# A change to a kernel

A Trainium2 kernel in raw Bass. Each change is traced through the code before it is run; then its result is given, and at the end why.

## The inputs

From the reference program:

~~~python
kernel_name = 'mk_sandwich_d1_jaxref_r8_cba5d4'
~~~

The reference program's inputs, by name, type and shape:

~~~text
L0_attn_x: float32 [16, 256, 256]
L0_attn_Wq_w: float32 [256, 256]
L0_attn_Wdkv_w: float32 [64, 256]
L0_attn_Wuk_w: float32 [256, 64]
L0_attn_Wuv_w: float32 [256, 64]
L0_attn_Wo_w: float32 [256, 256]
L0_ffn_router_w: float32 [256, 8]
L0_ffn_gate_up_w: float32 [8, 256, 256]
L0_ffn_down_w: float32 [8, 128, 256]
L0_ffn_shared_gate_w: float32 [256, 128]
L0_ffn_shared_up_w: float32 [256, 128]
L0_ffn_shared_down_w: float32 [128, 256]
~~~

## The kernel

This version passes the check below. Parts that the changes do not touch are left out, as marked.

~~~python
import concourse.bass as bass
from concourse import mybir
from contextlib import ExitStack
def sandwich_block_kernel(
    nc: bass.Bass,
    x: bass.AP,
    w_q: bass.AP,
    w_dkv: bass.AP,
    w_uk: bass.AP,
    w_uv: bass.AP,
    w_o: bass.AP,
    router_w: bass.AP,
# ... lines 13 to 18 left out
):
# ... lines 20 to 28 left out
    P = 128
    BATCH, T, C = x.shape
    NL = w_dkv.shape[0]
    HEADS = 16
    HS = C // HEADS
    TT = T // P
    CT = C // P
    HM = HEADS // CT
    EXPERTS, _, GU = gate_up_w.shape
    I = GU // 2
# ... lines 39 to 41 left out
    SCALE = float(HS) ** -0.5
    SHARED = EXPERTS
    NE = EXPERTS + 1
    GW = GU + EXPERTS
# ... lines 46 to 48 left out
    RING = 4
    Q_PARTS = [0, 0, 1, 1, 0, 2]
    K_PARTS = [0, 1, 0, 1, 2, 0]
    SROWS = HS * len(Q_PARTS)
    MROWS = 2
    UNIT = 2 * T + 2 * P
    UNITS = HEADS // 2
    GROUPS = HEADS // 4
    FILLS = 3 * GROUPS
    x_tok = x.rearrange("b (t p) c -> b p t c", p=P)
# ... lines 59 to 69 left out
    with ctx:
# ... lines 71 to 74 left out
        def sem(name):
            return ctx.enter_context(nc.semaphore(name))
        ident = sb("ident", [P, P])
        identb = sb("identb", [P, P], bf16)
        maskq = sb("maskq", [P, P], bf16)
        maskk = sb("maskk", [P, P], bf16)
        neg_half = sb("neg_half", [P, TT])
        gu_hi = sb("gu_hi", [P, NE, CT, GW], f32r)
        gu_lo = sb("gu_lo", [P, NE, CT, GW], f32r)
        dn_hi = sb("dn_hi", [P, NE, C], f32r)
        dn_lo = sb("dn_lo", [P, NE, C], f32r)
        ctx1 = ExitStack()
        def sb1(name, shape, dt=fp32):
# ... lines 88 to 93 stand in the diff
        st1 = sb1("st1", [P, TT, 6])
        mv1 = sb1("mv1", [P, TT, 2])
        rs1 = sb1("rs1", [P, TT])
        xt_hi = sb1("xt_hi", [P, CT, T], f32r)
        xt_lo = sb1("xt_lo", [P, CT, T], f32r)
        q_part = sb1("q_part", [P, 3, CT, T], bf16)
        k_part = sb1("k_part", [P, 3, CT, T], bf16)
        q_rest = sb1("q_rest", [P, CT, T])
        k_rest = sb1("k_rest", [P, CT, T])
        q_stack = sb1("q_stack", [P, 3, HEADS, T], bf16)
        k_stack = sb1("k_stack", [P, 3, HEADS, T], bf16)
        v_sb = sb1("v_sb", [P, 3, TT, HEADS, 32])
        rowmax = sb1("rowmax", [P, TT, HEADS])
        m_part = sb1("m_part", [HEADS, MROWS, T], bf16)
        prob_t = sb1("prob_t", [P, 4, UNIT])
        yt_sb = sb1("yt_sb", [P, 3, GROUPS, T])
        inv = sb1("inv", [P, TT, HEADS])
        y_sb = sb1("y_sb", [P, TT, C])
        sty = sb1("sty", [P, TT, 6])
        mvy = sb1("mvy", [P, TT, 2])
        rsy = sb1("rsy", [P, TT])
        x1_sb = sb1("x1_sb", [P, TT, C])
        st2 = sb1("st2", [P, TT, 6])
# ... lines 117 to 128 stand in the diff
        bn1_done = sem("bn1_done")
        stats1 = sem("stats1")
        veps1 = sem("veps1")
        rstd1 = sem("rstd1")
        xn_ready = sem("xn_ready")
        xt_done = sem("xt_done")
        xt_hi_ready = sem("xt_hi_ready")
        xt_lo_ready = sem("xt_lo_ready")
# ... lines 137 to 166 left out
        veps2 = sem("veps2")
        rstd2 = sem("rstd2")
        x1_stored = sem("x1_stored")
        xn2_stored = sem("xn2_stored")
        xn2_ready = sem("xn2_ready")
        third_stacked = sem("third_stacked")
        QD = 16 * (len(Q_PARTS) - 1)
        MD = 16 * MROWS
# ... lines 175 to 234 stand in the diff
                            last = nc.tensor.transpose(pt[n][:, ct * C + rt * P:ct * C + (rt + 1) * P],
                                                       raw[:, rt, ct * P:(ct + 1) * P], ident[:])
                last.then_inc(prep_pe, 1)
                for ct in range(CT):
                    last = nc.tensor.matmul(pt[2][0:NL, 0:C], wuk_raw[:, ct, :], wq_raw[:, ct, :],
                                            start=(ct == 0), stop=(ct == CT - 1))
                last.then_inc(prep_pe, 1)
                pe.wait_ge(prep_copied, 1)
                for ct in range(CT):
                    last = nc.tensor.matmul(pt[3][0:NL, 0:C], wuv_raw[:, ct, :], wo_t[:, ct, :],
                                            start=(ct == 0), stop=(ct == CT - 1))
                last.then_inc(prep_pe, 1)
                pe.wait_ge(prep_copied, 3)
                for n, eff in ((4, keff_t), (5, veff)):
                    for ct in range(CT):
                        last = nc.tensor.matmul(pt[n][:, ct * C:(ct + 1) * C], wdkv_raw[:, ct * P:(ct + 1) * P],
                                                eff[:], start=True, stop=True)
                last.then_inc(prep_pe, 1)
            @block.scalar
            def _(act):
                act.wait_ge(prep_pe, 1)
                nc.scalar.copy(wo_t[:], pt[1][:].rearrange("p (t n) -> p t n", t=CT)).then_inc(prep_copied, 1)
                act.wait_ge(prep_pe, 2)
# ... lines 258 to 303 stand in the diff
        w_ps = ctx1.enter_context(nc.psum_tensor("w_ps", [P, 512], fp32))
        w_half = w_ps[:, :].rearrange("p (t n) -> p t n", t=2)
        BODY = 3
        FIRST = 2
        LAST = FIRST + (BATCH - 3 - FIRST) // BODY * BODY - 1
        turns = [0]
        def steps_of(eng, step):
            for b in range(-3, FIRST):
# ... lines 312 to 318 left out
        def loads_of(b, k):
            return (b + 3) // 3 + 1 if isinstance(b, int) else turns[0] + ((k + 3) // 3 + 1)
        def present(b):
            return lambda lag: not isinstance(b, int) or 0 <= b + lag < BATCH
        def wait(eng, semaphore, value):
            if not isinstance(value, int) or value > 0:
                eng.wait_ge(semaphore, value)
        passed = sem("passed")
        def wait_apart(eng, semaphore, value):
            wait(eng, semaphore, value)
            if not isinstance(value, int):
# ... lines 330 to 335 stand in the diff
                stack, part, parts, stacked = ((q_stack, q_part, Q_PARTS, q_stacked), (k_stack, k_part, K_PARTS, k_stacked))[n]
                if which == 2:
                    stacked = third_stacked
                for r in range(len(parts)):
                    if parts[r] == which:
                        eng.dma_start(stack[r * HS:(r + 1) * HS, k % 3, :, :], part[:, which]).then_inc(stacked, 16)
            @block.sync
# ... lines 343 to 349 stand in the diff
                        wait_apart(sp, x1_ready, b - 1)
                        sp.dma_start(xr[:], x_tok[b - 2]).then_inc(xr_loaded, 16)
                    if on(2):
                        wait_apart(sp, st_done, b * UNITS)
                        for which, part_ready in enumerate((qk_p0, qk_p1)):
                            for n in range(2):
                                wait_apart(sp, part_ready, (b + 2) * 2 + n + 1)
                                stack_part(sp, k + 2, n, which)
                    if on(-2):
                        wait_apart(sp, x1_ready, b)
                        sp.dma_start(x1_tok[b - 2], x1_sb[:]).then_inc(x1_stored, 16)
                    if on(1):
                        wait_apart(sp, m_ready, b + 2)
                        for r in range(MROWS):
                            sp.dma_start(q_stack[SROWS + r:SROWS + r + 1, (k + 1) % 3, :, :],
                                         m_part[:, r, :]).then_inc(m_stacked, 16)
                    if on(-2):
                        wait_apart(sp, xn2_ready, b - 1)
                        sp.dma_start(xn2_tok[b - 2], xn2_sb[:]).then_inc(xn2_stored, 16)
                steps_of(sp, step)
                sp.wait_ge(x1_stored, 16 * (BATCH + 1))
                sp.wait_ge(xn2_stored, 16 * (BATCH + 1))
            @block.tensor
            def _(pe):
                def s_fill(b, k, f):
# ... lines 375 to 380 left out
                    qs, ks = q_stack[0:SROWS, k % 3], k_stack[0:SROWS, k % 3]
                    bank = s_ps[f % 2]
                    for j in range(2 if part < 2 else 4):
                        h = 4 * g + (2 * part + j if part < 2 else j)
                        qt, width = (1, T) if part < 2 else (0, P)
                        o = bank[:, j * width:(j + 1) * width]
# ... lines 387 to 389 left out
                def st_unit(b, k, u):
                    wait(pe, p_ready, b * UNITS + u - 1)
                    qs, ks = q_stack[0:SROWS + MROWS, k % 3], k_stack[0:SROWS + MROWS, k % 3]
                    bank = st_ps[u % 2]
# ... lines 394 to 401 left out
                def pv_group(b, k, g):
                    wait(pe, p_ready, b * UNITS + 2 * g + 2)
# ... lines 404 to 420 left out
                def step(b, k):
# ... lines 422 to 428 left out
                    for u in range(UNITS):
# ... lines 430 to 447 left out
                        if on(2) and u == 0:
                            take_w(xt_lo_ready, b + 3)
                            wait(pe, xn_ready, b + 3)
                            for c in range(CT):
                                for t in range(TT):
                                    last = nc.tensor.transpose(w_half[:, c, t * P:(t + 1) * P],
                                                               xn[:, t, c * P:(c + 1) * P], ident[:])
                            last.then_inc(xt_done, 1)
                        if on(2) and u in (1, 2):
                            n = u - 1
                            w = ((wq_hi, wq_lo), (wk_hi, wk_lo))[n]
# ... lines 459 to 463 left out
                        if on(2) and u == 3:
                            take_w(v_ready, b + 3)
                            for t in range(TT):
                                last = project(w_half[:, t, :],
                                               lambda a, c: xt[a[0]][:, c, t * P:(t + 1) * P],
                                               lambda a, c: (wv_hi, wv_lo)[a[1]][:, c, :])
                            last.then_inc(v_done, 1)
                        if on(-1) and u in (5, 6):
# ... lines 472 to 474 left out
                            for g in range(GROUPS):
                                last = nc.tensor.transpose(w_ps[:, g * P:(g + 1) * P],
                                                           yt_sb[:, (k - 1) % 3, g, t * P:(t + 1) * P], ident[:])
# ... lines 478 to 482 left out
            @block.scalar
            def _(act):
                def step(b, k):
                    on = present(b)
                    def copy_group(bb, kk, g):
                        wait(act, pv_done, bb * GROUPS + g + 1)
                        nc.scalar.copy(yt_sb[:, kk % 3, g, :], pv_ps[:, 0:T]).then_inc(yt_ready, 1)
                    def second_part(n):
# ... lines 491 to 496 stand in the diff
                            nc.scalar.activation(prob_t[:, u % 4, :], st_ps[u % 2][:, 0:UNIT], ACT.Exp,
                                                 scale=SCALE).then_inc(p_ready, 1)
                        if on(-1) and u == 0:
                            copy_group(b - 1, k - 1, GROUPS - 1)
                        if on(0) and u in (2, 4, 6):
                            copy_group(b, k, u // 2 - 1)
                        if on(2) and u == 0:
                            wait(act, xt_done, b + 3)
                            nc.scalar.copy(xt_hi[:], w_half).then_inc(xt_hi_ready, 1)
                        if on(2) and u in (1, 2):
                            n = u - 1
                            wait(act, qk_done, (b + 2) * 2 + n + 1)
                            wait(act, (q_stacked, k_stacked)[n], (b + 2) * QD)
                            wait(act, third_stacked, (b + 2) * 32)
                            nc.scalar.copy((q_part, k_part)[n][:, 0], w_half).then_inc(qk_p0, 1)
                        if on(2) and u == 2:
                            second_part(0)
                        if on(2) and u == 3:
                            second_part(1)
                            wait(act, v_done, b + 3)
                            wait(act, pv_done, b * GROUPS)
                            for t in range(TT):
                                last = nc.scalar.copy(v_sb[:, (k + 2) % 3, t, :, 0:HS],
                                                      w_half[:, t, :].rearrange("p (h d) -> p h d", h=HEADS))
                            last.then_inc(v_ready, 1)
                steps_of(act, step)
            @block.vector
            def _(dve):
                def step(b, k):
                    on = present(b)
                    def stats(src, st, mv, count, bn_done, done):
                        for t in range(TT):
                            nc.vector.bn_stats(st[:, t, :], src[:, t, :]).then_inc(bn_done, 1)
# ... lines 530 to 532 left out
                    def normalise(dst, src, mv, rs):
# ... lines 534 to 547 left out
                    for u in range(UNITS):
# ... lines 549 to 552 left out
                        if on(2) and u == 0:
                            wait(dve, xt_hi_ready, b + 3)
                            nc.vector.tensor_tensor(xt_lo[:], w_half, xt_hi[:].bitcast(fp32), ALU.subtract).then_inc(xt_lo_ready, 1)
# ... lines 556 to 558 left out
                        if on(2) and u in (1, 2):
# ... lines 560 to 562 left out
                            nc.vector.tensor_tensor((q_rest, k_rest)[n][:], w_half, (q_part, k_part)[n][:, 0],
                                                    ALU.subtract).then_inc(qk_rest, 1)
# ... lines 565 to 570 left out
                        if on(-1) and u in (5, 6):
# ... lines 572 to 578 left out
                            nc.vector.tensor_tensor(y_sb[:, t, :].rearrange("p (h d) -> p h d", d=HS), heads[:, :, 0:HS],
                                                    inv[:, t, :].unsqueeze(2).to_broadcast([P, HEADS, HS]),
                                                    ALU.mult).then_inc(y_ready, 1)
                            if t == 1:
                                wait(dve, y_ready, b * TT)
                                stats(y_sb, sty, mvy, b - 1, bny_done, statsy)
                        if on(1) and u == 4:
                            wait(dve, mt_done, b + 2)
                            wait(dve, m_stacked, (b + 1) * MD)
                            nc.vector.tensor_copy(m_part[:, 0, :], w_ps[0:HEADS, 0:T]).then_inc(m_chain, 1)
# ... lines 589 to 594 stand in the diff
                            normalise(xn2_sb, x1_sb, mv2, rs2).then_inc(xn2_ready, 1)
                        if on(3) and u == 5:
                            wait(dve, x_loaded[k % 3], loads_of(b, k) * 16)
                            stats(xa[:, k % 3], st1, mv1, b + 3, bn1_done, stats1)
                        if on(3) and u == 7:
                            wait(dve, rstd1, b + 4)
                            wait(dve, xt_done, b + 3)
                            normalise(xn, xa[:, k % 3], mv1, rs1).then_inc(xn_ready, 1)
                steps_of(dve, step)
            @block.gpsimd
            def _(pool):
# ... lines 606 to 612 left out
                def step(b, k):
                    on = present(b)
                    if on(-2):
                        wait_apart(pool, lny, b - 1)
                        wait_apart(pool, xr_loaded, 16 * (b - 1))
                        wait_apart(pool, x1_stored, 16 * (b - 1))
                        wait_apart(pool, xn2_stored, 16 * (b - 1))
                        nc.gpsimd.tensor_tensor(x1_sb[:], y_sb[:], xr[:], ALU.add).then_inc(x1_ready, 1)
                    if on(2):
                        for n, (part, rest, stacked) in enumerate(((q_part, q_rest, q_stacked), (k_part, k_rest, k_stacked))):
                            wait_apart(pool, qk_p1, (b + 2) * 2 + n + 1)
                            nc.gpsimd.tensor_tensor(part[:, 2], rest[:], part[:, 1], ALU.subtract).then_inc(qk_p2, 1)
                            if n == 0:
                                wait_apart(pool, st_done, b * UNITS)
                            wait_apart(pool, qk_p2, (b + 2) * 2 + n + 1)
                            stack_part(pool, k + 2, n, 2)
                    if on(-2):
                        wait_apart(pool, stats2, (b - 1) * TT)
                        rstd(mv2, rs2, b - 2, veps2, rstd2)
                    if on(3):
                        wait_apart(pool, stats1, (b + 4) * TT)
                        rstd(mv1, rs1, b + 3, veps1, rstd1)
                    if on(-1):
                        wait_apart(pool, statsy, b * TT)
                        rstd(mvy, rsy, b - 1, vepsy, rstdy)
# ... lines 638 to 644 left out
        def experts_pass(c, name, n_blocks, shared):
            def sb3(nm, shape, dt=fp32):
                return c.enter_context(nc.sbuf_tensor(f"{name}_{nm}", shape, dt))
            def sem3(nm):
                return c.enter_context(nc.semaphore(f"{name}_{nm}"))
# ... lines 650 to 690 left out
            def _(sp):
                for n in range(2):
                    sp.sem_inc(o_stored[n], 16)
                def step(m, k, turn):
                    on = present3(m)
                    if shared and on(2):
                        wait_apart(sp, et_done, m - 1)
                        sp.dma_start(tok[:, (k + 2) % RING], xn2_tile[m + 2]).then_inc(loaded[(k + 2) % RING], 16)
                    if not shared and on(-2):
                        wait_apart(sp, f_ready, m + 1)
                        sp.dma_start(o_dram[m - 2], o_sb[:, k % 2]).then_inc(o_stored[k % 2], 16)
                steps3(sp, step)
                if not shared:
                    for n in range(2):
                        sp.wait_ge(o_stored[n], 16 * (n_blocks // 2 + 1))
            @block.gpsimd
            def _(pool):
# ... lines 708 to 716 left out
            def _(pe):
# ... lines 718 to 723 left out
                def step(m, k, turn):
# ... lines 725 to 728 left out
                    if on(2):
                        wait(pe, loaded[(k + 2) % RING], 16 * ((k + 2) // RING + 1 + (turn if turn is not None else 0)))
# ... lines 731 to 746 left out
                    if on(-1):
# ... lines 748 to 750 left out
                        nc.tensor.transpose(ht_ps[:, 0:P], hid[:, (k - 1) % 2, :], ident[:]).then_inc(ht_done, 1)
# ... lines 752 to 766 left out
            def _(act):
                def step(m, k, turn):
                    on = present3(m)
                    if on(2):
                        wait(act, et_done, m + 3)
                        wait(act, gu_done, m + 1)
                        nc.scalar.copy(et_hi[:, k % 2], et_ps[:, 0:C].rearrange("p (c n) -> p c n", c=CT)).then_inc(et_hi_ready, 1)
                    if on(-2):
                        wait(act, dn_done, m - 1)
                        if shared:
                            dst = f_shared[:, bass.ds(m - 2, 1), :].rearrange("p a c -> p (a c)") if turn is not None \
                                else f_shared[:, m - 2, :]
                        else:
                            wait(act, o_stored[k % 2], 16 * (k // 2 + (turn * (RING // 2) if turn is not None else 0)))
                            dst = o_sb[:, k % 2]
                        nc.scalar.copy(dst, f_ps[k % 2][:, 0:C]).then_inc(f_ready, 1)
                    if on(-1):
                        wait(act, ht_done, m)
                        nc.scalar.copy(ht_hi[:, (k - 1) % 2], ht_ps[:, 0:P]).then_inc(ht_hi_ready, 1)
                    if on(0):
                        if shared:
                            wait(act, gu_done, m + 1)
                        else:
                            wait(act, p_ready2, m + 1)
                        wait(act, ga_ready, m - 1)
                        nc.scalar.activation(th[:, k % 2], gu_ps[k % RING][:, 0:I], ACT.Tanh,
                                             scale=0.5 if shared else half_p[:, k % RING, 0:1]).then_inc(th_ready, 1)
                    if on(1):
                        wait(act, gu_done, m + 2)
                        if shared:
                            nc.scalar.copy(lg[:, (k + 1) % RING], gu_ps[(k + 1) % RING][:, GU:GU + 8]).then_inc(lg_ready, 1)
                        else:
                            nc.scalar.activation(lg[:, (k + 1) % RING, 0:1], gu_ps[(k + 1) % RING][:, GU:GU + 1],
                                                 ACT.Exp, scale=-1.0).then_inc(lg_ready, 1)
                steps3(act, step)
            @block.vector
            def _(dve):
                def step(m, k, turn):
                    on = present3(m)
                    if on(2):
                        wait(dve, et_hi_ready, m + 3)
                        nc.vector.tensor_tensor(et_lo[:, k % 2], et_ps[:, 0:C].rearrange("p (c n) -> p c n", c=CT),
                                                et_hi[:, k % 2].bitcast(fp32), ALU.subtract).then_inc(et_lo_ready, 1)
                    if on(-1):
                        wait(dve, ht_hi_ready, m)
                        nc.vector.tensor_tensor(ht_lo[:, (k - 1) % 2], ht_ps[:, 0:P], ht_hi[:, (k - 1) % 2].bitcast(fp32),
                                                ALU.subtract).then_inc(ht_lo_ready, 1)
                    if on(0):
                        wait(dve, th_ready, m + 1)
                        nc.vector.scalar_tensor_tensor(out=ga[:, k % 2], in0=th[:, k % 2], scalar=1.0,
                                                       in1=gu_ps[k % RING][:, 0:I], op0=ALU.add, op1=ALU.mult).then_inc(ga_ready, 1)
                        wait(dve, ht_done, m - 1)
                        wait(dve, ga_ready, m + 1)
                        if shared:
                            nc.vector.tensor_tensor(hid[:, k % 2], ga[:, k % 2], gu_ps[k % RING][:, I:GU], ALU.mult).then_inc(h_ready, 1)
                        else:
                            nc.vector.scalar_tensor_tensor(out=hid[:, k % 2], in0=ga[:, k % 2], scalar=half_p[:, k % RING, 1:2],
                                                           in1=gu_ps[k % RING][:, I:GU], op0=ALU.mult, op1=ALU.mult).then_inc(h_ready, 1)
                    if on(1):
                        r = (k + 1) % RING
                        if shared:
                            wait_apart(dve, lg_ready, m + 2)
                            nc.vector.max(top8[:, r], lg[:, r]).then_inc(max_ready, 1)
                            wait_apart(dve, max_ready, m + 2)
                            nc.vector.max_index(top_at[:, r], top8[:, r], lg[:, r]).then_inc(at_ready, 1)
                            wait(dve, at_ready, m + 2)
                            dst = at_f[:, bass.ds(m + 1, 1), :].rearrange("p a c -> p (a c)") if turn is not None else at_f[:, m + 1, :]
                            nc.vector.tensor_copy(dst, top_at[:, r, 0:2]).then_inc(top_ready, 1)
                        else:
                            wait(dve, lg_ready, m + 2)
                            nc.vector.tensor_scalar(lg[:, r, 1:2], lg[:, r, 0:1], 2.0, 2.0, ALU.mult, ALU.add).then_inc(lg1_ready, 1)
                            wait(dve, lg1_ready, m + 2)
                            nc.vector.reciprocal(half_p[:, r, 0:1], lg[:, r, 1:2]).then_inc(p_half_ready, 1)
                            wait(dve, p_half_ready, m + 2)
                            nc.vector.tensor_scalar(half_p[:, r, 1:2], half_p[:, r, 0:1], half_p[:, r, 0:1], 4.0,
                                                    ALU.mult, ALU.mult).then_inc(p_ready2, 1)
# ... lines 843 to 845 left out
        with ExitStack() as c5:
# ... lines 847 to 882 left out
            def _(pool):
                imprecise = dict(allow_small_or_imprecise_dtypes=True)
                nc.gpsimd.iota(cols8[:], pattern=[[1, EXPERTS]], base=0, channel_multiplier=0, **imprecise).then_inc(iotas, 1)
                nc.gpsimd.iota(colsf[:], pattern=[[1, BLOCKS]], base=0, channel_multiplier=0, **imprecise).then_inc(iotas, 1)
                nc.gpsimd.iota(colsb[:], pattern=[[1, BLOCKS]], base=0, channel_multiplier=0, **imprecise).then_inc(iotas, 1)
                nc.gpsimd.iota(colsp[:], pattern=[[1, P]], base=0, channel_multiplier=0, **imprecise).then_inc(iotas, 1)
                nc.gpsimd.iota(tokid[:], pattern=[[P, TILES]], base=-TOKENS // 2, channel_multiplier=1, **imprecise).then_inc(iotas, 1)
# ... lines 890 to 894 left out
                nc.gpsimd.affine_select(out=before[:], in_=before[:], compare_op=ALU.is_gt, fill=0.0, base=0,
                                        pattern=[[1, P]], channel_multiplier=-1).then_inc(iotas, 1)
            @block.tensor
            def _(pe):
# ... lines 899 to 901 left out
                nc.tensor.matmul(rank_ps[:, 0:TILES * EXPERTS], before[:], flat, start=True, stop=True).then_inc(ranks_done, 1)
                nc.tensor.matmul(total_ps[:, 0:TILES * EXPERTS], ones[:], flat, start=True, stop=True).then_inc(ranks_done, 1)
# ... lines 904 to 908 left out
            def _(dve):
                steps = [0]
                def step(ins):
                    steps[0] += 1
                    ins.then_inc(r_chain, 1)
                    dve.wait_ge(r_chain, steps[0])
# ... lines 915 to 944 left out
                for n in range(2 * TILES):
# ... lines 946 to 949 left out
                    nc.vector.tensor_scalar(of_block[:, n % RB, :], colsb[:], part_f[:, 1, k, t:t + 1], tokid[:, t:t + 1],
                                            ALU.is_equal, ALU.mult).then_inc(hot_made, 1)
# ... lines 952 to 963 left out
        with ExitStack() as c4:
# ... lines 965 to 984 left out
            def _(sp):
                for g in range(groups + 2):
                    if g < groups:
                        if g >= 2:
                            sp.wait_ge(fin_ready, g - 1)
                        sp.dma_start(x1_in[:, g % 2], x1_tile[g * Q:(g + 1) * Q].rearrange("t p c -> p t c")).then_inc(x1_loaded[g % 2], 16)
                    if g >= 2:
                        sp.wait_ge(fin_ready, g - 1)
                        sp.dma_start(out_tile[(g - 2) * Q:(g - 1) * Q].rearrange("t p c -> p t c"), fin[:, g % 2]).then_inc(out_stored, 16)
                        sp.wait_ge(out_stored, 16 * (g - 1))
            @block.gpsimd
            def _(pool):
# ... lines 997 to 1016 left out
            def _(dve):
# ... lines 1018 to 1063 left out
~~~

## The check

Each version is built for the chip and then run in the instruction-level simulator with its race detector on. The run must end, and the outputs must be finite and agree with the reference within bounds. A version can fail by a data race, a semaphore race, a deadlock, NaN or inf, wrong values, a read of memory that it has not written, or a refusal by the build. The simulator fills memory that was never written with NaN and refuses most reads of bytes that still belong to an earlier tile. The race detector takes semaphore waits and drains, with what follows from them, as order. Queue order serves between TensorE's matmuls and transposes, except in the row-tile case below; on another engine it does not order a compute instruction's write after an earlier compute instruction's read, whatever the distance. It also counts as data races, when nothing orders them, two engines on one PSUM bank and 32-partition quadrant, reads included; two matmuls from different row tiles of one tiling mode into one bank and quadrant; and two Pool instructions in which different Q7 cores both read or both write the same 16 partitions, the cores being counted from each operand's start partition. A wait on an engine's compute instruction covers its earlier compute instructions. Most reads of SBUF or PSUM bytes last written under another tensor's name are refused, padding included.

## Change 1, to the kernel above

~~~diff
--- before.py
+++ after.py
@@ -88,6 +88,8 @@
             return ctx1.enter_context(nc.sbuf_tensor(name, shape, dt))
         wq_hi, wq_lo, wk_hi, wk_lo, wv_hi, wv_lo = (
             sb1(n, [P, CT, C], f32r) for n in ("wq_hi", "wq_lo", "wk_hi", "wk_lo", "wv_hi", "wv_lo"))
+        gu_raw = sb1("gu_raw", [P, NE, CT, GU])
+        r_raw = sb1("r_raw", [P, CT, EXPERTS])
         xa = sb1("xa", [P, 3, TT, C])
         xr = sb1("xr", [P, TT, C])
         xn = sb1("xn", [P, TT, C])
@@ -117,12 +119,14 @@
         mv2 = sb1("mv2", [P, TT, 2])
         rs2 = sb1("rs2", [P, TT])
         xn2_sb = sb1("xn2_sb", [P, TT, C])
+        dn_raw = yt_sb[:, :, :, :].rearrange("p a b c -> p (a b c)")[:, 0:NE * C].rearrange("p (e c) -> p e c", e=NE)
         consts_ready = sem("consts_ready")
         w_loaded = sem("w_loaded")
         prep_pe = sem("prep_pe")
         prep_copied = sem("prep_copied")
-        gu_loaded = [sem(f"gu_loaded{n}") for n in range(3)]
-        gu_split = sem("gu_split")
+        ex_loaded = sem("ex_loaded")
+        ex_upper = sem("ex_upper")
+        ex_split = sem("ex_split")
         prep_chain = sem("prep_chain")
         x_loaded = [sem(f"x_loaded{n}") for n in range(3)]
         xr_loaded = sem("xr_loaded")
@@ -175,60 +179,62 @@
         with ExitStack() as c0:
             def sb0(name, shape, dt=fp32):
                 return c0.enter_context(nc.sbuf_tensor(name, shape, dt))
-            wq_raw = sb0("wq_raw", [P, CT, C])
-            wo_raw = sb0("wo_raw", [P, CT, C])
-            wuk_raw = sb0("wuk_raw", [P, CT, NL])
-            wuv_raw = sb0("wuv_raw", [P, CT, NL])
-            wdkv_raw = sb0("wdkv_raw", [NL, C])
-            wo_t = sb0("wo_t", [P, CT, C])
-            keff_t = sb0("keff_t", [NL, C])
-            veff = sb0("veff", [NL, C])
-            full = sb0("full", [P, 3, CT, C])
-            r_raw = sb0("r_raw", [P, CT, EXPERTS])
-            gu_raw = prob_t[:, :, :].rearrange("p a b -> p (a b)")[:, 0:3 * CT * GU].rearrange(
-                "p (e c n) -> p e c n", e=3, c=CT)
-            dn_raw = yt_sb[:, :, :, :].rearrange("p a b c -> p (a b c)")[:, 0:NE * C].rearrange(
-                "p (e c) -> p e c", e=NE)
+            raws = prob_t[:, :, :].rearrange("p a b -> p (a b)")
+            at = [0]
+            def raw_view(rows, *dims):
+                n = dims[0] * dims[-1] if len(dims) == 2 else dims[0]
+                at[0] += n
+                v = raws[0:rows, at[0] - n:at[0]]
+                return v.rearrange("p (t n) -> p t n", t=dims[0]) if len(dims) == 2 else v
+            wq_raw = raw_view(P, CT, C)
+            wo_raw = raw_view(P, CT, C)
+            wuk_raw = raw_view(P, CT, NL)
+            wuv_raw = raw_view(P, CT, NL)
+            wo_t = raw_view(P, CT, C)
+            wdkv_raw = raw_view(NL, C)
+            keff_t = raw_view(NL, C)
+            veff = raw_view(NL, C)
             pt = [c0.enter_context(nc.psum_tensor(f"pt{n}", [P, 512], fp32)) for n in range(6)]
             block = c0.enter_context(nc.Block())
             @block.sync
             def _(sp):
-                for dst, src in ((wq_raw, w_q), (wo_raw, w_o), (wuk_raw, w_uk), (wuv_raw, w_uv),
-                                 (r_raw, router_w)):
+                for dst, src in ((wq_raw, w_q), (wo_raw, w_o), (wuk_raw, w_uk), (wuv_raw, w_uv)):
                     sp.dma_start(dst[:], src.rearrange("(t p) n -> p t n", p=P)).then_inc(w_loaded, 16)
                 sp.dma_start(wdkv_raw[:], w_dkv).then_inc(w_loaded, 16)
-                sp.dma_start(dn_raw[:, 0:EXPERTS, :], down_w.rearrange("e i c -> i e c")).then_inc(w_loaded, 16)
-                sp.dma_start(dn_raw[:, SHARED, :], shared_down_w).then_inc(w_loaded, 16)
-                for e in range(NE):
-                    if e >= 3:
-                        sp.wait_ge(gu_split, e - 2)
-                    if e < EXPERTS:
-                        sp.dma_start(gu_raw[:, e % 3], gate_up_w[e].rearrange("(t p) n -> p t n", p=P)).then_inc(gu_loaded[e % 3], 32)
-                    else:
-                        sp.dma_start(gu_raw[:, e % 3, :, 0:I], shared_gate_w.rearrange("(t p) n -> p t n", p=P)).then_inc(gu_loaded[e % 3], 16)
-                        sp.dma_start(gu_raw[:, e % 3, :, I:GU], shared_up_w.rearrange("(t p) n -> p t n", p=P)).then_inc(gu_loaded[e % 3], 16)
+                sp.dma_start(xa[:, 0], x_tok[0]).then_inc(x_loaded[0], 16)
+                for dst, src in ((r_raw[:], router_w), (gu_raw[:, SHARED, :, 0:I], shared_gate_w),
+                                 (gu_raw[:, SHARED, :, I:GU], shared_up_w)):
+                    sp.dma_start(dst, src.rearrange("(t p) n -> p t n", p=P)).then_inc(ex_loaded, 16)
+                for ct in range(CT):
+                    sp.dma_start(gu_raw[:, 0:EXPERTS, ct, :],
+                                 gate_up_w[:, ct * P:(ct + 1) * P, :].rearrange("e p n -> p e n")).then_inc(ex_loaded, 16)
+                sp.dma_start(dn_raw[:, 0:EXPERTS, :], down_w.rearrange("e i c -> i e c")).then_inc(ex_loaded, 16)
+                sp.dma_start(dn_raw[:, SHARED, :], shared_down_w).then_inc(ex_loaded, 16)
             @block.gpsimd
             def _(pool):
                 nc.gpsimd.memset(ident[:], 0.0).then_inc(consts_ready, 1)
+                pool.wait_ge(consts_ready, 1)
+                nc.gpsimd.affine_select(out=ident[:], in_=ident[:], compare_op=ALU.not_equal, fill=1.0, base=0,
+                                        pattern=[[-1, P]], channel_multiplier=1).then_inc(consts_ready, 1)
                 nc.gpsimd.memset(maskq[:], 0.0).then_inc(consts_ready, 1)
                 nc.gpsimd.memset(maskk[:], 0.0).then_inc(consts_ready, 1)
                 nc.gpsimd.memset(neg_half[:], -0.5).then_inc(consts_ready, 1)
                 nc.gpsimd.memset(v_sb[:], 0.0).then_inc(consts_ready, 1)
-                pool.wait_ge(consts_ready, 6)
+                for w in (gu_hi, gu_lo):
+                    nc.gpsimd.memset(w[:, 0:EXPERTS, :, GU + 1:GW].bitcast(fp32), 0.0).then_inc(consts_ready, 1)
+                pool.wait_ge(consts_ready, 8)
                 nc.gpsimd.memset(v_sb[:, :, :, :, HS:HS + 1], 1.0).then_inc(consts_ready, 1)
-                nc.gpsimd.affine_select(out=ident[:], in_=ident[:], compare_op=ALU.not_equal, fill=1.0, base=0,
-                                        pattern=[[-1, P]], channel_multiplier=1).then_inc(consts_ready, 1)
                 nc.gpsimd.affine_select(out=maskq[:], in_=maskq[:], compare_op=ALU.is_ge, fill=MASK, base=0,
                                         pattern=[[-1, P]], channel_multiplier=1).then_inc(consts_ready, 1)
                 nc.gpsimd.affine_select(out=maskk[:], in_=maskk[:], compare_op=ALU.is_ge, fill=MASK, base=0,
                                         pattern=[[1, P]], channel_multiplier=-1).then_inc(consts_ready, 1)
-                pool.wait_ge(consts_ready, 10)
                 nc.gpsimd.tensor_copy(identb[:], ident[:]).then_inc(consts_ready, 1)
-                pool.wait_ge(w_loaded, 16 * 8)
-                nc.gpsimd.tensor_scalar(dn_raw[:], dn_raw[:], 0.5, None, ALU.mult).then_inc(consts_ready, 1)
+                for n in (1, 2):
+                    nc.gpsimd.memset(k_stack[SROWS:P, n], -1.0).then_inc(consts_ready, 1)
             @block.tensor
             def _(pe):
-                pe.wait_ge(consts_ready, 12)
+                pe.wait_ge(consts_ready, 2)
+                pe.wait_ge(w_loaded, 16 * 5)
                 for n, raw in enumerate((wq_raw, wo_raw)):
                     for ct in range(CT):
                         for rt in range(CT):
@@ -258,46 +264,30 @@
                 nc.scalar.copy(keff_t[:], pt[2][0:NL, 0:C]).then_inc(prep_copied, 1)
                 act.wait_ge(prep_pe, 3)
                 nc.scalar.copy(veff[:], pt[3][0:NL, 0:C]).then_inc(prep_copied, 1)
-                for e in range(NE):
-                    act.wait_ge(gu_loaded[e % 3], 32 * (e // 3 + 1))
-                    nc.scalar.copy(gu_hi[:, e, :, 0:GU], gu_raw[:, e % 3]).then_inc(prep_copied, 1)
+                for n, (bank, hi) in enumerate(((0, wq_hi), (4, wk_hi))):
+                    if n == 1:
+                        act.wait_ge(prep_pe, 4)
+                    for ct in range(CT):
+                        nc.scalar.copy(hi[:, ct, :].rearrange("p (m d h) -> p m h d", m=CT, h=HM),
+                                       pt[bank][:, ct * C:(ct + 1) * C].rearrange("p (h m d) -> p m h d", m=CT, h=HM)
+                                       ).then_inc(prep_copied, 1)
+                nc.scalar.copy(wv_hi[:], pt[5][:].rearrange("p (t n) -> p t n", t=CT)).then_inc(prep_copied, 1)
             @block.vector
             def _(dve):
-                steps = [0]
-                def step(ins):
-                    steps[0] += 1
-                    ins.then_inc(prep_chain, 1)
-                    dve.wait_ge(prep_chain, steps[0])
-                for w in (gu_hi, gu_lo):
-                    step(nc.vector.memset(w[:, 0:EXPERTS, :, GU + 1:GW].bitcast(fp32), 0.0))
-                nc.vector.memset(k_stack[SROWS:P], -1.0).then_inc(consts_ready, 1)
-                dve.wait_ge(prep_pe, 1)
-                for ct in range(CT):
-                    step(nc.vector.tensor_copy(
-                        full[:, 0, ct, :].rearrange("p (m d h) -> p m h d", m=CT, h=HM),
-                        pt[0][:, ct * C:(ct + 1) * C].rearrange("p (h m d) -> p m h d", m=CT, h=HM)))
-                dve.wait_ge(prep_pe, 4)
-                for ct in range(CT):
-                    step(nc.vector.tensor_copy(
-                        full[:, 1, ct, :].rearrange("p (m d h) -> p m h d", m=CT, h=HM),
-                        pt[4][:, ct * C:(ct + 1) * C].rearrange("p (h m d) -> p m h d", m=CT, h=HM)))
-                step(nc.vector.tensor_copy(full[:, 2], pt[5][:].rearrange("p (t n) -> p t n", t=CT)))
-                for n, (hi, lo) in enumerate(((wq_hi, wq_lo), (wk_hi, wk_lo), (wv_hi, wv_lo))):
-                    step(nc.vector.tensor_copy(hi[:], full[:, n]))
-                    step(nc.vector.tensor_tensor(lo[:], full[:, n], hi[:].bitcast(fp32), ALU.subtract))
-                dve.wait_ge(consts_ready, 12)
-                for hi, lo, raw in [(gu_hi[:, SHARED, :, GU:GW], gu_lo[:, SHARED, :, GU:GW], r_raw[:])] + [
-                        (gu_hi[:, e, :, GU:GU + 1], gu_lo[:, e, :, GU:GU + 1], r_raw[:, :, e:e + 1]) for e in range(EXPERTS)]:
-                    step(nc.vector.tensor_copy(hi, raw))
-                    step(nc.vector.tensor_tensor(lo, raw, hi.bitcast(fp32), ALU.subtract))
-                step(nc.vector.tensor_copy(dn_hi[:], dn_raw[:]))
-                step(nc.vector.tensor_tensor(dn_lo[:], dn_raw[:], dn_hi[:].bitcast(fp32), ALU.subtract))
-                for e in range(NE):
-                    dve.wait_ge(prep_copied, 3 + e + 1)
-                    nc.vector.tensor_tensor(gu_lo[:, e, :, 0:GU], gu_raw[:, e % 3], gu_hi[:, e, :, 0:GU].bitcast(fp32),
-                                            ALU.subtract).then_inc(gu_split, 1)
-                dve.wait_ge(gu_split, NE)
-                dve.wait_ge(consts_ready, 12)
+                nc.vector.memset(k_stack[SROWS:P, 0], -1.0).then_inc(prep_chain, 1)
+                for n, (bank, hi, lo) in enumerate(((0, wq_hi, wq_lo), (4, wk_hi, wk_lo))):
+                    for ct in range(CT):
+                        dve.wait_ge(prep_copied, 3 + n * CT + ct + 1)
+                        order = "p (m d h) -> p m h d"
+                        nc.vector.tensor_tensor(lo[:, ct, :].rearrange(order, m=CT, h=HM),
+                                                pt[bank][:, ct * C:(ct + 1) * C].rearrange("p (h m d) -> p m h d", m=CT, h=HM),
+                                                hi[:, ct, :].bitcast(fp32).rearrange(order, m=CT, h=HM),
+                                                ALU.subtract).then_inc(prep_chain, 1)
+                dve.wait_ge(prep_copied, 3 + 2 * CT + 1)
+                nc.vector.tensor_tensor(wv_lo[:], pt[5][:].rearrange("p (t n) -> p t n", t=CT), wv_hi[:].bitcast(fp32),
+                                        ALU.subtract).then_inc(prep_chain, 1)
+                dve.wait_ge(prep_chain, 2 * CT + 2)
+                dve.wait_ge(consts_ready, 14)
         st_ps = [ctx1.enter_context(nc.psum_tensor(f"st_ps{n}", [P, 1024], fp32)) for n in range(2)]
         s_ps = [ctx1.enter_context(nc.psum_tensor(f"s_ps{n}", [P, 512], fp32)) for n in range(2)]
         pv_ps = ctx1.enter_context(nc.psum_tensor("pv_ps", [P, 512], fp32))
@@ -330,6 +320,12 @@
                 eng.sem_inc(passed, 1)
         FILLS_AT = [(1, range(3, 5)), (1, range(5, 7)), (1, range(7, 10)), (1, range(10, 12)),
                     (1, ()), (1, ()), (1, ()), (2, range(0, 3))]
+        DN_PIECES = 3
+        PIECES = [(dn_hi[:, e:e + 3], dn_lo[:, e:e + 3], dn_raw[:, e:e + 3], 0.5) for e in range(0, NE, 3)] + [
+            (gu_hi[:, e, :, 0:GU], gu_lo[:, e, :, 0:GU], gu_raw[:, e], 1.0) for e in range(NE)]
+        def piece_at(b, u):
+            n = (b + 2) * UNITS + u if isinstance(b, int) else -1
+            return n if 0 <= n < len(PIECES) else None
         with ctx1, ExitStack() as c2:
             block = c2.enter_context(nc.Block())
             def stack_part(eng, k, n, which):
@@ -343,7 +339,7 @@
             def _(sp):
                 def step(b, k):
                     on = present(b)
-                    if on(3):
+                    if on(3) and k > -3:
                         wait_apart(sp, xn_ready, b + 1)
                         sp.dma_start(xa[:, k % 3], x_tok[b + 3]).then_inc(x_loaded[k % 3], 16)
                     if on(-2):
@@ -491,6 +487,13 @@
                         wait(act, qk_rest, (b + 2) * 2 + n + 1)
                         nc.scalar.copy((q_part, k_part)[n][:, 1], (q_rest, k_rest)[n][:]).then_inc(qk_p1, 1)
                     for u in range(UNITS):
+                        n = piece_at(b, u)
+                        if n == len(PIECES) - 1:
+                            act.wait_ge(ex_split, DN_PIECES)
+                        if n is not None:
+                            act.wait_ge(ex_loaded, 16 * 7)
+                            hi, _, raw, scale = PIECES[n]
+                            nc.scalar.activation(hi, raw, ACT.Copy, scale=scale).then_inc(ex_upper, 1)
                         if on(0):
                             wait(act, st_done, b * UNITS + u + 1)
                             wait(act, pv_done, b * GROUPS + u // 2 - 1)
@@ -589,6 +592,20 @@
                             wait(dve, m_chain, b + 2)
                             nc.vector.tensor_tensor(m_part[:, 1, :], w_ps[0:HEADS, 0:T], m_part[:, 0, :],
                                                     ALU.subtract).then_inc(m_ready, 1)
+                        n = piece_at(b, u)
+                        if n is not None:
+                            dve.wait_ge(ex_upper, n + 1)
+                            hi, lo, raw, scale = PIECES[n]
+                            nc.vector.scalar_tensor_tensor(out=lo, in0=raw, scalar=scale, in1=hi.bitcast(fp32),
+                                                           op0=ALU.mult, op1=ALU.subtract).then_inc(ex_split, 1)
+                        if n == len(PIECES) - 1:
+                            for j, (which, raw) in enumerate(((slice(SHARED, NE), r_raw[:].unsqueeze(1)),
+                                                              (slice(0, EXPERTS), r_raw[:].rearrange("p c e -> p e c").unsqueeze(3)))):
+                                cols = slice(GU, GW) if j == 0 else slice(GU, GU + 1)
+                                hi, lo = gu_hi[:, which, :, cols], gu_lo[:, which, :, cols]
+                                nc.vector.tensor_copy(hi, raw).then_inc(ex_upper, 1)
+                                dve.wait_ge(ex_upper, n + 2 + j)
+                                nc.vector.tensor_tensor(lo, raw, hi.bitcast(fp32), ALU.subtract).then_inc(ex_split, 1)
                         if on(-2) and u == 5:
                             wait(dve, rstd2, b - 1)
                             wait(dve, xn2_stored, 16 * (b - 1))
~~~

### Trace

1. The hunks in order.
- H1: new `ctx1` tensors `gu_raw` [P, NE, CT, GU] and `r_raw`.
- H2: `dn_raw` (view of `yt_sb`) moves outward; `gu_loaded`, `gu_split` give way to `ex_loaded`, `ex_upper`, `ex_split`.
- H3: raw weights, `wo_t`, `keff_t`, `veff` become views of `prob_t`; `full` goes; SP loads `xa[:, 0]` and seven `ex_loaded` DMAs in the prep block; Pool is reordered, takes the `gu_hi`/`gu_lo` pad memsets and `k_stack` slots 1, 2; PE waits on `consts_ready` 2 and `w_loaded` 80.
- H4: ACT copies `pt[0]`, `pt[4]`, `pt[5]` into `wq_hi`, `wk_hi`, `wv_hi`; DVE forms the `lo` parts from PSUM and memsets `k_stack` slot 0.
- H5: `PIECES`, `piece_at`.
- H6: SP skips the load at `k = -3`.
- H7: ACT writes the `hi` pieces in the main loop.
- H8: DVE writes the `lo` pieces and the router columns.

2. Shapes. `w_half` views 512 columns as `t=2` and is copied to `xt_hi` [P, CT, T], so CT = 2, T = 256, C = 256, HS = 16, TT = 2, HM = 8, UNIT = 768, UNITS = 8, GROUPS = 4, SROWS = 96. The router copy of 8 columns gives EXPERTS = 8, NE = 9. `shared_gate_w` is [256, 128], so I = 128, GU = 256. NL is at most 128.

3. Views (H2, H3). `prob_t` holds 4 × 768 = 3072 floats per partition. The views take 512 + 512 + 2·NL + 2·NL + 512 + 256 + 256 + 256 = 2304 + 4·NL, which is 2816 at NL = 128. They are disjoint and fit. `dn_raw` takes 2304 of the 3072 floats of `yt_sb`. Slot 0 is floats 0–1023, so it overlaps pieces 0 (0–767) and 1 (768–1535).

4. Space (H1). Added: 9·2·256·4 = 18432 B and 64 B for `r_raw`. Removed at the prep peak: 14336 + 4 × 1024 + 64 B = 18496 B at NL = 128, so that peak is unchanged. In the main block the named SBUF tensors sum by hand to about 55.5 KiB (outer) plus 145 KiB (`ctx1`, `gu_raw` included), roughly 200.5 KiB. The Trainium skill, "SBUF — State Buffer", gives about 208 KiB usable, which leaves more than 5 KiB. PSUM allocations are untouched.

5. `consts_ready` (H3). Pool increments: `ident` memset 1, select 2, `maskq` 3, `maskk` 4, `neg_half` 5, `v_sb` 6, two pad memsets 7 and 8, ones column 9, mask selects 10 and 11, `identb` 12, `k_stack` 13 and 14. DVE's old increment now goes to `prep_chain`, so Pool is the only incrementer and 14 matches DVE's final wait. Does the removed `wait_ge(consts_ready, 10)` leave the `identb` copy unordered? `pool.wait_ge(consts_ready, 8)` precedes it and covers the select at 2. The same wait orders the ones column and the mask selects after their memsets.

6. Pool neighbours. `memset(k_stack[SROWS:P, n])` starts at partition 96, so the core counted first writes partitions 96–111. Its unordered neighbours since the wait at 8 write `v_sb`, `maskq`, `maskk`, `identb` from partition 0, where cores 6 and 7 hold partitions 96–127. These are different tensors and different bytes. The two `k_stack` memsets share one start partition and write different slots. Whether the detector's Q7 rule counts partitions across different tensors is not stated; by bytes, no conflict arises. This stays a residual doubt.

7. PE in prep. `w_loaded` has five DMAs and only the full 80 is waited on. `ident` is covered by `consts_ready` 2. The matmuls read `wo_t` after `prep_copied` 1 and `keff_t`, `veff` after 3, both from ACT alone.

8. Prep PSUM (H4). ACT increments: 1–3 as before, `wq_hi` 4, 5, `wk_hi` 6, 7, `wv_hi` 8. `pt[0]` is [P, 512] fp32, one bank, with both `ct` halves in it. DVE's first subtract waits `prep_copied >= 3 + 0 + 0 + 1 = 4` and reads `pt[0][:, 0:256]`. ACT's next instruction, the `ct = 1` copy, reads `pt[0][:, 256:512]` with no wait before it and increments to 5. Does anything order DVE's read against that copy? DVE has waited only for 4, and ACT never waits on `prep_chain`. Both operands span 128 partitions, hence all four quadrants. The Trainium skill, "PSUM — Partial Sum Buffer", states that ScalarE and VectorE reads of one bank and quadrant collide even at disjoint columns, and the check counts that pairing as a data race. The pair is unordered on every schedule.

9. The same pattern recurs on `pt[4]`: DVE waits for 6 and reads columns 0–255 while ACT's copy 7 reads columns 256–511. The `ct = 1` subtracts (waits 5, 7) and `wv_lo` (wait 8) follow all ACT reads of their banks and are ordered.

10. Operand legality (H4, H7, H8). Each DVE subtract takes at most one PSUM input. ACT writes f32r outputs, as the old `gu_hi` copy did from SBUF and `xt_hi` does from PSUM; the patterns have three free dims of 2, 8, 16. Router copies: `r_raw` unsqueezed gives [P, 1, 2, 8] against `gu_hi[:, 8:9, :, 256:264]`, and [P, 8, 2, 1] against `gu_hi[:, 0:8, :, 256:257]`. The shapes agree, and no printed rule forbids them.

11. First load (H6). At b = -3, k = -3, `loads_of` gives 1, so DVE waits `x_loaded[0] >= 16`, supplied by the prep DMA. At b = 0 the wait is 32, one more load. The value of `k` passed in lines 312–318 is left out.

12. Pieces (H5, H7, H8). There are 3 + 9 = 12 pieces: b = -2, u = 0..7 gives 0–7, and b = -1, u = 0..3 gives 8–11. `ex_loaded` has 3 + 2 + 2 = 7 DMAs, matching `16 * 7`. `ex_upper`: ACT brings it to 12; DVE waits 12 before its own copies raise it to 13 and 14, and it waits `n + 2 + j` = 13, 14. The increments are ordered. ACT's first write to `yt_sb` is `copy_group` at b = 0, u = 2, after `act.wait_ge(ex_split, DN_PIECES)` at b = -1, u = 3, which covers DVE's three `dn_raw` reads and, through `ex_upper`, ACT's own. DVE reaches piece 2 at b = -2, long before, so no cycle forms.

13. `prob_t` reuse. The Exp at b = 0 overwrites the views after the prep block has ended; the names agree, since all are `prob_t`.

14. Weighing. Space and operands point to a successful build. The semaphore counts agree. The ACT and DVE reads of bank `pt[0]` in step 8 are unordered on every schedule and occur in the prep block; the doubt of step 6 is only possible and would fall in the same class. The forecast is a data race, a PSUM bank conflict on `pt[0]`, repeated on `pt[4]`.

Verdict before the run: it fails with a data race (chance of passing: 5 in 100).

### Result

The version failed with a data race.

~~~text
RaceCondition: Serialization hazard (Pool instruction with Q7 core 6 writing SBUF partitions 96-111 then Pool instruction with Q7 core 0 writing SBUF partitions 96-111): the earlier instruction is Pool instruction #17 and engine Pool is only synchronized with Pool instructions through #13 when the current instruction issues; two Q7 cores both reading, or both writing, the same 16 SBUF partitions at the same time can corrupt data and hang the Pool engine (seen on trn2 hardware). Make the Pool engine wait for the earlier instruction's completion before it issues the current one.
Earlier instruction:
I-86 :  PL TensorCopy out=[dt.bfloat16@identb_set:[[128, 128], [1, 128]]] in=[dt.float32@ident_set:[[128, 128], [1, 128]]]  update:S[consts_ready]++1
Current instruction:
I-87 :  PL Memset out=[dt.bfloat16@k_stack_set+1183744:[[12288, 32], [1, 4096]]] mode=Const constant=49024  update:S[consts_ready]++1
~~~

## Trying a fix

The message names Pool instruction #17, the `identb` copy, and the following `memset(k_stack[SROWS:P, n], -1.0)`. The copy starts at partition 0, so core 6 writes 96-111; the memset starts at `SROWS` = 96, so core 0 writes 96-111. Pool is synchronized only through #13, by the wait for 8. Step 6 saw these cores but wrongly leaned on different bytes: the rule counts partitions. The added `k_stack` memsets set it off. A wait for `consts_ready` 12 must precede them; it also covers the ones column and mask selects, and the two memsets share their cores. The PSUM conflict of steps 8 and 9 remains, so each DVE subtract must wait for both ACT copies of its bank: 5 for `pt[0]`, 7 for `pt[4]`.

~~~diff
--- before.py
+++ after.py
@@ -230,4 +230,5 @@
                                         pattern=[[1, P]], channel_multiplier=-1).then_inc(consts_ready, 1)
                 nc.gpsimd.tensor_copy(identb[:], ident[:]).then_inc(consts_ready, 1)
+                pool.wait_ge(consts_ready, 12)
                 for n in (1, 2):
                     nc.gpsimd.memset(k_stack[SROWS:P, n], -1.0).then_inc(consts_ready, 1)
@@ -278,5 +279,5 @@
                 for n, (bank, hi, lo) in enumerate(((0, wq_hi, wq_lo), (4, wk_hi, wk_lo))):
                     for ct in range(CT):
-                        dve.wait_ge(prep_copied, 3 + n * CT + ct + 1)
+                        dve.wait_ge(prep_copied, 3 + (n + 1) * CT)
                         order = "p (m d h) -> p m h d"
                         nc.vector.tensor_tensor(lo[:, ct, :].rearrange(order, m=CT, h=HM),
~~~

Pool's twelfth increment is the `identb` copy's own, so the wait for 12 ends every partition-0 instruction before core 0 writes 96-111. The DVE waits of 5 and 7 are reached by ACT alone, which never waits on DVE in this block, so no cycle arises and no count changes. The remaining risk is a fault hidden later: the main-loop pieces or an operand form. The counts there agreed, so a pass is likely. Chance of passing: 80 in 100.

The patched version passed the check.

The run confirms that the patched version passes in the simulator; it was not run on a chip. The Pool wait cures the reported fault. The DVE hunk was never tested alone, so that the bank conflict would have been reported is not proven. Given up are the overlap of the `k_stack` memsets with Pool's preceding instructions and that of the `ct = 0` subtracts with ACT's `ct = 1` copies.

## Why change 1 failed

The check's rule decides: different Q7 cores writing the same 16 partitions need a wait or an explicit drain between them, with the cores counted from each operand's start partition, whether or not the tensors differ. Before the change VectorE ran the `k_stack` memset, so no such pair existed. The Trainium skill, "GPSIMD Engine Reference", confirms that consecutive Pool instructions are no barrier between cores; the message says that the harm was seen on trn2 hardware.

The trace in hindsight. The trace reached the outcome by another cause than the one reported. Step 8 decided the forecast with the ACT and DVE reads of `pt[0]`. The patched version orders that pair and the one on `pt[4]`, its waits being 5 and 7 in place of 4 and 6 for the `ct = 0` subtracts.

Step 6 found the reported pair but was false in "Whether the detector's Q7 rule counts partitions across different tensors is not stated": the check's rule goes by cores and partitions, whatever the tensor. Step 14 was false in "only possible": the last Pool wait is for 8 and the `identb` copy is increment 12, so the pair is unordered on every schedule.

Step 4 was false in "so that peak is unchanged": the removed tensors come to 13312 + 3 × 1024 + 64 = 16448 B at this kernel's NL = 64, since only `wdkv_raw`, `keff_t` and `veff` are [NL, C], so the prep peak grows by 2048 B. Its main-block sum is also low: the printed tensors come to about 56.4 KiB plus 145.5 KiB, roughly 202 KiB, which still fits. Step 11 rested on left-out lines.

To carry over. When a change puts a compute instruction on Pool, compare the start partition of each of its operands with those of the earlier Pool compute instructions that no wait or drain has yet covered. Where both instructions read, or both write, the same 16 partitions with different cores, counted from each operand's start partition, the later one needs a wait for the earlier one's completion or an explicit drain before it, even when the tensors differ.
